# A change to a kernel

A Trainium2 kernel in raw Bass. Each change is traced through the code before it is run; then its result is given, and at the end why.

## The inputs

From the reference program:

~~~python
kernel_name = 'mk_conv_seq_d1_conv_nchw256_1f5c59'
~~~

The reference program's inputs, by name, type and shape:

~~~text
x: float32 [16, 256, 128, 128]
L0_conv_w_in: float32 [16, 256]
L0_conv_w_out: float32 [256, 16]
~~~

## The kernel

This version passes the check below.

~~~python
from contextlib import ExitStack
import itertools
import math
import numpy as np
import concourse.bass as bass
from concourse import mybir
ALU = mybir.AluOpType
ACT = mybir.ActivationFunctionType
AX_X = mybir.AxisListType.X
F32 = mybir.dt.float32
BF16 = mybir.dt.bfloat16
FP8 = mybir.dt.float8e4
U32 = mybir.dt.uint32
P = 128
B, C, H, W = 16, 256, 128, 128
M = 16
NK = C // P
ROWS = 8
TILES = H // ROWS
SLOTS = 23
SPARE = SLOTS - TILES
GROUPS = 4
MG = M // GROUPS
HW_ = W // 2 + 1
NBINS = 180
BAND = 32
BANDS = P // BAND
PARTS = 3
AHEAD = 2
WARM_BEFORE = {10: 8, 11: 12, 12: 14, 13: 16, 14: 18, 15: 18}
PAIRS = 2 * TILES
BLOCKS = 4
BLOCK_TILES = TILES // BLOCKS
BROWS = H // BLOCKS
CHUNK = 4
ROWS_AT = {0: (1, 0), 1: (1, 1), 4: (2, 0), 5: (2, 1), 8: (3, 0), 9: (3, 1)}
ORDER = [(t + i, k) for t in range(0, TILES, 2) for k in range(NK) for i in range(2)]
ADDED = {pair: n + 1 for n, pair in enumerate(ORDER)}
FIRST_STORES = 6
NEEDED = max(ADDED[t, k] for t in range(TILES - SPARE) for k in range(NK))
HIGH_RATIO, ALPHA, BETA = 0.3, 1.2, 0.8
NEAR2 = 15.0 ** 2
FAR2 = 165.0 ** 2
GAIN_STEP = (ALPHA - BETA) / 2
GAIN_BASE = BETA / GAIN_STEP
REACH = -NEAR2 * FAR2
NOT_A_PEAK = 2.0 ** -8
def spectrum_tables():
    kh = np.arange(H)
    kw = np.arange(HW_)
    wrap = lambda k: (k + 64) % 128 - 64
    y = np.stack([wrap(kh)[:, None] + 0 * kw, wrap(-kh)[:, None] + 0 * kw])
    x = np.stack([wrap(kw) + 0 * kh[:, None], wrap(-kw) + 0 * kh[:, None]])
    f = np.float32
    theta64 = np.arctan2(y.astype(np.float64), x.astype(np.float64))
    theta = (np.degrees(theta64 + math.pi) - 0.5).astype(f)
    high = np.sqrt((y * y + x * x).astype(f)) > f(HIGH_RATIO * 64)
    degrees = np.round(np.degrees(theta64 + math.pi) % 180.0, 9) % 180.0
    bins = np.clip(np.ceil(degrees) - 1, 0, NBINS - 1).astype(np.int64)
    bins = (bins + NBINS // 2) % NBINS
    bins[0][~high[0]] = -1
    bins[1][~high[1] | (x[0] == 0) | (x[0] == -64)] = -1
    assert abs(ALPHA - 1 - (1 - BETA)) < 1e-12
    reach = np.where(high[0], REACH, np.array([-1e30, 1e30])[:, None, None]).astype(f)
    to_columns = lambda a: np.ascontiguousarray(a.transpose(1, 0, 2))
    return to_columns(theta), to_columns(bins.astype(f)), to_columns(reach)
def column_tiers():
    bins = spectrum_tables()[1]
    tiers = []
    for first, end in itertools.pairwise((0, 20, 31, 42, 53, HW_)):
        reached = bins[:, :, first:end]
        reached = reached[reached >= 0]
        lo, hi = (0, NBINS) if first == 0 else (int(reached.min()), int(reached.max()) + 1)
        tiers.append((first, end, lo, hi))
    return tiers
def row_order():
    h = np.arange(H // 2).reshape(BLOCKS // 2, 2, BANDS, CHUNK)
    return h.transpose(0, 3, 2, 1).reshape(-1)
def transform_tables():
    n = np.arange(P)
    turn = 2 * math.pi / P
    cos = np.cos(turn * (np.outer(n, n) % P))
    sin = np.sin(turn * (np.outer(n, n) % P))
    fold_cos = np.cos(turn * (n[:64, None] + 0.5) * n)
    fold_sin = np.sin(turn * (n[:64, None] + 0.5) * n)
    re_rows = np.concatenate([2 * cos[1:64], cos[0:1]]) / P
    im_rows = np.concatenate([cos[64:65], -2 * sin[1:64]]) / P
    tables = {
        "cos_sin_cos_w": np.concatenate([cos[:, :HW_], -sin[:, :HW_], -cos[:, :HW_]], axis=1) / P,
        "fold": np.concatenate([fold_cos, fold_sin]),
        "back_h": np.concatenate([fold_cos.T[:, row_order()], fold_sin.T[:, row_order()]], axis=1),
        "back_w": GAIN_STEP * np.concatenate([re_rows, im_rows]),
        "sine_back_w": GAIN_STEP * np.concatenate([im_rows[1:], im_rows[0:1], -re_rows[63:], -re_rows[:63]]),
        "late_sine_back_w": -GAIN_STEP * np.concatenate([im_rows[1:], im_rows[0:1], -re_rows[63:], -re_rows[:63]]),
        "ident": np.eye(P),
        "gather": ((n % BAND < PARTS) * (1.0 / M / 4))[:, None],
    }
    ends = np.cumsum([a.shape[1] for a in tables.values()])
    places = {name: slice(int(end) - a.shape[1], int(end)) for (name, a), end in zip(tables.items(), ends)}
    return np.concatenate(list(tables.values()), axis=1).astype(np.float32), places
def spectral_filter(nc, x, w_in_t, w_out_t, mats, theta, bins, bin_numbers, reach, out):
    tiers = column_tiers()
    onehot_len = sum((end - first) * (hi - lo) for first, end, lo, hi in tiers)
    x_tiles = x.rearrange("b (k p) (t r) w -> b t p k (r w)", k=NK, r=ROWS)
    out_tiles = out.rearrange("b (k p) (t r) w -> b t p k (r w)", k=NK, r=ROWS)
    with ExitStack() as ctx:
        def sb(name, shape, dt=F32):
            return ctx.enter_context(nc.sbuf_tensor(name, shape, dt))
        def sem(name):
            return ctx.enter_context(nc.semaphore(name))
        xs = sb("x_slots", [P, SLOTS, NK, ROWS * W])
        mats_sb = sb("mats_sb", [P, mats.shape[1]])
        w_in_sb = sb("w_in_sb", [P, NK, BAND])
        w_out_sb = sb("w_out_sb", [P, 2, C])
        theta_sb = sb("theta_sb", [P, 2, HW_])
        onehot_sb = sb("onehot_sb", [P, onehot_len], FP8)
        first_bins = sb("first_column_bins", [P, NBINS], BF16)
        by_tier, at = [], 0
        free_slots = xs[:, TILES:SLOTS].rearrange("p s k n -> p (s k n)")
        neg_onehot = free_slots.bitcast(BF16)[:, 0:onehot_len]
        for first, end, lo, hi in tiers:
            n = (end - first) * (hi - lo)
            by_tier.append([a[:, at:at + n].rearrange("p (k b) -> p k b", k=end - first)
                            for a in (onehot_sb[:], neg_onehot)])
            at += n
        tables_at = (SPARE - 1) * NK * ROWS * W
        bins_sb = free_slots[:, tables_at:tables_at + 2 * HW_].rearrange("p (s k) -> p s k", s=2)
        numbers_sb = free_slots[:, tables_at + 256:tables_at + 256 + NBINS]
        reach_sb = sb("reach_sb", [P, 2, HW_])
        image = sb("image", [P, 2 * M * HW_])
        xt = image[:, 32:32 + M * H].rearrange("p (m h) -> p m h", m=M)
        half_done = image[:].rearrange("p (m c k) -> p m c k", m=M, c=2)
        late_rows = sb("late_rows", [P, M, ROWS])
        spectrum = sb("spectrum", [P, M, 2 * HW_])
        pc = sb("projected", [P, 2 * W])
        energy = pc[:, 0:NBINS]
        GW = MG * HW_
        room = sb("room", [P, 2 * 512])
        y_sb = [room[:, 512 * s:512 * s + 512] for s in range(2)]
        parts = sb("magnitude_parts", [P, PARTS * HW_ + BAND - PARTS], BF16)
        small = sb("small", [P, 4])
        top = sb("top", [P, 8])
        top_at = sb("top_at", [P, 8], U32)
        matrix = {name: mats_sb[:, columns] for name, columns in transform_tables()[1].items()}
        turned = spectrum[:].rearrange("p m k -> p (m k)")[:, 0:H * M]
        by_mode = turned.rearrange("p (h m) -> p m h", m=M)
        turned_rows = turned.rearrange("p (d b i n) -> p d b i n", d=2, b=BLOCKS // 2, i=CHUNK)
        squares = [image[:, g * 2 * GW:(g + 1) * 2 * GW].rearrange("p (c n) -> p c n", c=2) for g in range(GROUPS)]
        roots = [squares[g][:, 0] for g in range(GROUPS)]
        rest = room[:, 0:HW_]
        es = room[:, 68:250]
        level = room[:, 252:432]
        mask = room[:, 436:616]
        vals = room[:, 620:800]
        dist = room[:, 0:260].rearrange("p (n s k) -> p n s k", n=2, s=2)
        near = room[:, 264:394].rearrange("p (s k) -> p s k", s=2)
        inside = room[:, 396:526].rearrange("p (s k) -> p s k", s=2)
        gain = room[:, 528:528 + HW_]
        ps = ctx.enter_context(nc.psum_tensor("ps", [P, 8, 512], F32))
        expanded = [ps[:, 2 * n:2 * n + 2, :] for n in range(3)]
        pj = ps[:, 6, 0:2 * W]
        tr = ps[:, 6, 2 * W:4 * W].rearrange("p (r n) -> p r n", r=2)
        yp = ps[:, 7, :].rearrange("p (i n) -> p i n", i=CHUNK)
        half = [ps[:, 2 * g:2 * g + 2, 0:GW] for g in range(GROUPS)]
        back_h = [ps[:, g, :].rearrange("p (m n) -> p m n", m=MG) for g in range(GROUPS)]
        spec = [ps[:, 2 * g:2 * g + 2, 0:GW].rearrange("p c (m k) -> p c m k", m=MG) for g in range(GROUPS)]
        mag_sums = ps[:, 0, 0:HW_]
        e_bands = ps[:, 2, 0:NBINS]
        es_ps = ps[:, 1, 0:NBINS]
        tables_in = sem("tables_in")
        cleared = sem("cleared")
        x_loaded = [sem(f"x_loaded{s}") for s in range(SLOTS)]
        slot_free = [sem(f"slot_free{s}") for s in range(SLOTS)]
        projected = sem("projected_ready")
        pc_copied = sem("projected_copied")
        transposed = sem("transposed")
        xt_written = sem("projected_t_written")
        y_ready = sem("y_ready")
        y_copied = sem("y_copied")
        ex_ready = sem("expanded_ready")
        added = sem("added")
        folded = sem("folded")
        u_ready = sem("u_ready")
        u_copied = sem("u_copied")
        z_ready = sem("z_ready")
        z_copied = sem("z_copied")
        squared = sem("squared")
        squares_added = sem("squares_added")
        rooted = sem("rooted")
        modes_summed = sem("modes_summed")
        parts_ready = sem("parts_ready")
        energy_ready = sem("energy_ready")
        energy_copied = sem("energy_copied")
        bcast_ready = sem("bcast_ready")
        gained = sem("gained")
        v_ready = sem("v_ready")
        v_copied = sem("v_copied")
        vec = sem("vector_step")
        N_TABLES = 6 + 2 * BANDS
        class Batch:
            def __init__(self, number):
                self.number = number
            def at(self, per_batch, n):
                return per_batch * self.number + n
            def slot(self, t):
                return (TILES * self.number + t) % SLOTS
            def loads(self, t):
                return (TILES * self.number + t) // SLOTS + 1
            def freed(self, t):
                slot = self.slot(t)
                uses = (TILES * self.number + t) // SLOTS
                return 16 * (NK * uses + (1 if slot >= TILES else 0))
            def before(self):
                return Batch(self.number - 1)
        def batches(step):
            for number in range(B):
                step(Batch(number))
        block = ctx.enter_context(nc.Block())
        @block.sync
        def _(sp):
            sp.wait_ge(cleared, 2)
            sp.dma_start(w_in_sb[:, :, 0:M], w_in_t.rearrange("(k p) m -> p k m", k=NK)).then_inc(tables_in, 16)
            sp.dma_start(mats_sb[:], mats).then_inc(tables_in, 16)
            def load(b, t):
                slot = b.slot(t)
                if b.freed(t) > 0:
                    sp.wait_ge(slot_free[slot], b.freed(t))
                sp.dma_start(xs[:, slot], x_tiles[b.number, t]).then_inc(x_loaded[slot], 16)
            def store(b, n):
                t, k = ORDER[n]
                slot = b.slot(t)
                sp.wait_ge(added, b.at(PAIRS, n + 1))
                sp.dma_start(out_tiles[b.number, t][:, k], xs[:, slot, k]).then_inc(slot_free[slot], 16)
            def step(b):
                issued = 0
                for t in range(TILES):
                    if b.number > 0 and t >= SPARE:
                        due = min(FIRST_STORES + NK * (t - SPARE), NEEDED)
                        for n in range(issued, due):
                            store(b.before(), n)
                        issued = due
                    load(b, t)
                    if b.number == 0 and t == 0:
                        for n in range(2 * BANDS):
                            sp.dma_start(w_out_sb[M * n:M * n + M, n % 2, :], w_out_t).then_inc(tables_in, 16)
                        sp.dma_start(theta_sb[:], theta).then_inc(tables_in, 16)
                        sp.dma_start(bins_sb, bins).then_inc(tables_in, 16)
                        sp.dma_start(numbers_sb, bin_numbers).then_inc(tables_in, 16)
                        sp.dma_start(reach_sb[:], reach).then_inc(tables_in, 16)
                if b.number > 0:
                    for n in range(issued, PAIRS):
                        store(b.before(), n)
            batches(step)
            for n in range(PAIRS):
                store(Batch(B - 1), n)
            for slot in range(SLOTS):
                total = len(range(slot, B * TILES, SLOTS))
                sp.wait_ge(slot_free[slot], 16 * (NK * total + (1 if slot >= TILES else 0)))
        @block.tensor
        def _(pe):
            idle = matrix["ident"].bitcast(BF16)
            def project(b, t):
                pe.wait_ge(x_loaded[b.slot(t)], b.loads(t) * 16)
                if t >= 1:
                    pe.wait_ge(xt_written, b.at(TILES, t))
                for k in range(NK):
                    for j in range(BANDS):
                        rows = j if t < TILES // 2 else BANDS - 1 - j
                        mm = nc.tensor.matmul(pj[BAND * j:BAND * j + BAND, :], w_in_sb[:, k, :],
                                              xs[:, b.slot(t), k, 2 * W * rows:2 * W * rows + 2 * W],
                                              start=(k == 0), stop=(k == NK - 1),
                                              tile_position=(0, BAND * j), skip_group_check=True)
                mm.then_inc(projected, 1)
            def turn_tile(b, t):
                pe.wait_ge(pc_copied, b.at(TILES, t + 1))
                for r in range(2):
                    to = r if t < TILES // 2 else 1 - r
                    mm = nc.tensor.transpose(tr[:, to, :], pc[:, W * r:W * r + W], matrix["ident"])
                mm.then_inc(transposed, 1)
            def keep_warm(products, bank=7):
                for _ in range(products):
                    nc.tensor.matmul(ps[:, bank, 0:C], idle[:, 0:P], idle, start=True, stop=True,
                                     skip_group_check=True)
            def filter_rows(b, block, part):
                if part == 0:
                    if block == 0:
                        pe.wait_ge(v_copied, b.at(GROUPS, GROUPS))
                    else:
                        pe.wait_ge(y_copied, b.at(BLOCKS, block))
                late = block >= BLOCKS // 2
                half_block = BLOCKS - 1 - block if late else block
                for i in range(CHUNK // 2 * part, CHUNK // 2 * part + CHUNK // 2):
                    rows = CHUNK - 1 - i if late else i
                    for sine in range(2):
                        table = matrix["back_w" if not sine else "late_sine_back_w" if late else "sine_back_w"]
                        mm = nc.tensor.matmul(yp[:, i, :], turned_rows[:, sine, half_block, rows, :], table,
                                              start=(sine == 0), stop=(sine == 1), skip_group_check=True)
                if part == 1:
                    mm.then_inc(y_ready, 1)
            def expand(b, s):
                block = ORDER[2 * s][0] // BLOCK_TILES
                pe.wait_ge(y_copied, b.at(BLOCKS, block + 1))
                if s > 0:
                    pe.wait_ge(added, b.at(PAIRS, 2 * s - 1))
                for n in (2 * s, 2 * s + 1):
                    t, k = ORDER[n]
                    for i in range(2):
                        chunk = 2 * (t % BLOCK_TILES) + i
                        stands = 2 * BANDS - 1 - chunk if block >= BLOCKS // 2 else chunk
                        g, e = stands % BANDS, stands // BANDS
                        rows = slice(BAND * g, BAND * g + BAND)
                        mm = nc.tensor.matmul(expanded[n % 3][:, i, :], w_out_sb[rows, e, P * k:P * k + P],
                                              y_sb[block % 2][rows, :], start=True, stop=True,
                                              tile_position=(BAND * g, 0), skip_group_check=True)
                    mm.then_inc(ex_ready, 1)
            def stream(old, new):
                if old:
                    keep_warm(10, 5)
                    filter_rows(old, 0, 0)
                    filter_rows(old, 0, 1)
                    keep_warm(5, 5)
                ahead = AHEAD if old else 0
                for s in range(TILES + 1 if new else TILES):
                    if old and s < TILES:
                        expand(old, s)
                    if new and ahead <= s - 1:
                        turn_tile(new, s - 1)
                    if old and s in ROWS_AT:
                        filter_rows(old, *ROWS_AT[s])
                    if new and ahead <= s < TILES:
                        if s in WARM_BEFORE:
                            if old:
                                pe.wait_ge(y_copied, old.at(BLOCKS, BLOCKS))
                            keep_warm(WARM_BEFORE[s])
                        project(new, s)
                if new:
                    keep_warm(4)
            def transform(b):
                pe.wait_ge(folded, b.at(TILES // 2, TILES // 2))
                if b.number > 0:
                    pe.wait_ge(added, b.at(PAIRS, 0))
                for g in range(GROUPS):
                    for m in range(MG):
                        place = slice(2 * HW_ * (m % 2), 2 * HW_ * (m % 2) + 2 * HW_)
                        for d in range(2):
                            table = matrix["cos_sin_cos_w"][:, HW_ * d:HW_ * d + 2 * HW_]
                            mm = nc.tensor.matmul(half[g][64 * d:64 * d + 64, m // 2, place],
                                                  xt[:, MG * g + m, 64 * d:64 * d + 64], table,
                                                  start=True, stop=True, tile_position=(0, 64 * d),
                                                  skip_group_check=True)
                    mm.then_inc(u_ready, 1)
                for g in range(GROUPS):
                    pe.wait_ge(u_copied, b.at(GROUPS, g + 1))
                    for c in range(2):
                        mm = nc.tensor.matmul(spec[g][:, c], matrix["fold"], half_done[:, MG * g:MG * g + MG, c, :],
                                              start=True, stop=True, skip_group_check=True)
                    mm.then_inc(z_ready, 1)
            def sum_modes(b):
                pe.wait_ge(z_copied, b.at(2 * GROUPS, 2))
                for g in range(GROUPS):
                    pe.wait_ge(rooted, b.at(GROUPS, g + 1))
                    for m in range(MG):
                        mm = nc.tensor.matmul(mag_sums, matrix["ident"], roots[g][:, HW_ * m:HW_ * m + HW_],
                                              start=(g == 0 and m == 0), stop=(g == GROUPS - 1 and m == MG - 1),
                                              skip_group_check=True)
                    mm.then_inc(modes_summed, 1)
            def sum_bins(b):
                if b.number == 0:
                    pe.wait_ge(slot_free[SLOTS - 1], 16)
                pe.wait_ge(parts_ready, b.at(1, 1))
                columns = [(first + i, lo, hi, table[:, i]) for (first, end, lo, hi), (table, _) in
                           zip(tiers, by_tier) for i in range(end - first)]
                for k, lo, hi, counts in columns:
                    j = k % BANDS
                    mm = nc.tensor.matmul(e_bands[BAND * j:BAND * j + BAND, lo:hi],
                                          parts[:, PARTS * k:PARTS * k + BAND],
                                          counts if k else first_bins[:],
                                          start=(k < BANDS), stop=(k >= HW_ - BANDS),
                                          tile_position=(0, BAND * j), skip_group_check=True)
                mm.then_inc(energy_ready, 1)
                keep_warm(3, 3)
                pe.wait_ge(energy_copied, b.at(2, 2))
                everywhere = matrix["gather"].to_broadcast([P, P])
                for n, shift in enumerate((0, 0, 1, -1)):
                    to = slice(max(shift, 0), NBINS + min(shift, 0))
                    of = slice(max(-shift, 0), NBINS + min(-shift, 0))
                    mm = nc.tensor.matmul(es_ps[:, to], everywhere, energy[:, of],
                                          start=(n == 0), stop=(n == 3), skip_group_check=True)
                mm.then_inc(bcast_ready, 1)
                pe.wait_ge(z_copied, b.at(2 * GROUPS, 2 * GROUPS))
            def back(b):
                for g in range(GROUPS):
                    pe.wait_ge(gained, b.at(GROUPS, g + 1))
                    for m in range(MG):
                        mm = nc.tensor.matmul(back_h[g][:, m, :], spectrum[:, MG * g + m, 1:1 + P], matrix["back_h"],
                                              start=True, stop=True, skip_group_check=True)
                    mm.then_inc(v_ready, 1)
            def step(b):
                if b.number > 0:
                    for t in range(AHEAD):
                        project(b, t)
                        keep_warm(4)
                        turn_tile(b, t)
                        keep_warm(6)
                    keep_warm(2)
                    back(b.before())
                stream(b.before() if b.number > 0 else None, b)
                transform(b)
                sum_modes(b)
                keep_warm(6, 1)
                sum_bins(b)
            pe.wait_ge(cleared, 2)
            pe.wait_ge(tables_in, 16 * N_TABLES)
            batches(step)
            back(Batch(B - 1))
            stream(Batch(B - 1), None)
        @block.scalar
        def _(act):
            def copy_projected(b, t):
                act.wait_ge(projected, b.at(TILES, t + 1))
                nc.scalar.copy(pc[:], pj).then_inc(pc_copied, 1)
            def write_turned(b, t):
                act.wait_ge(transposed, b.at(TILES, t + 1))
                if t > TILES // 2:
                    act.wait_ge(folded, b.at(TILES // 2, t - TILES // 2))
                to = xt[:, :, ROWS * t:ROWS * t + ROWS] if t < TILES // 2 else late_rows[:]
                rows = to.rearrange("p m (j r) -> p r j m", r=2)
                src = tr.rearrange("p r (j m) -> p r j m", j=BANDS)[:, :, :, 0:M]
                nc.scalar.copy(rows, src).then_inc(xt_written, 1)
            def copy_rows(b, block):
                act.wait_ge(y_ready, b.at(BLOCKS, block + 1))
                if block >= 2:
                    act.wait_ge(ex_ready, b.at(PAIRS, 2 * BLOCK_TILES * (block - 1)))
                nc.scalar.copy(y_sb[block % 2].rearrange("p (i n) -> p i n", i=CHUNK), yp).then_inc(y_copied, 1)
            def stream(old, new):
                if old:
                    copy_rows(old, 0)
                ahead = AHEAD if old else 0
                for s in range(TILES + 1 if new else TILES):
                    if new and ahead <= s - 1:
                        write_turned(new, s - 1)
                    if old and s in ROWS_AT and ROWS_AT[s][1] == 1:
                        copy_rows(old, ROWS_AT[s][0])
                    if new and ahead <= s < TILES:
                        copy_projected(new, s)
            def transform(b):
                for g in range(GROUPS):
                    act.wait_ge(u_ready, b.at(GROUPS, g + 1))
                    to = half_done[:, MG * g:MG * g + MG].rearrange("p (i m) c k -> p i (m c k)", i=2)
                    nc.scalar.copy(to, half[g]).then_inc(u_copied, 1)
                def square(g):
                    act.wait_ge(z_ready, b.at(GROUPS, g + 1))
                    for c in (1, 0):
                        nc.scalar.activation(squares[g][:, c].rearrange("p (m k) -> p m k", m=MG),
                                             spec[g][:, c], ACT.Square).then_inc(squared, 1)
                def root(g):
                    act.wait_ge(squares_added, b.at(GROUPS, g + 1))
                    nc.scalar.activation(roots[g], squares[g][:, 0], ACT.Sqrt).then_inc(rooted, 1)
                square(0)
                square(1)
                for g in range(2, GROUPS):
                    root(g - 2)
                    square(g)
                root(GROUPS - 2)
                root(GROUPS - 1)
            def copy_energy(b):
                act.wait_ge(energy_ready, b.at(1, 1))
                n = NBINS // 2
                nc.scalar.copy(energy[:, 0:n], e_bands[:, n:NBINS]).then_inc(energy_copied, 1)
                nc.scalar.copy(energy[:, n:NBINS], e_bands[:, 0:n]).then_inc(energy_copied, 1)
            def back(b):
                act.wait_ge(v_ready, b.at(GROUPS, GROUPS))
                for g in range(2):
                    nc.scalar.copy(by_mode[:, MG * g:MG * g + MG, :], back_h[g]).then_inc(v_copied, 1)
            def step(b):
                if b.number > 0:
                    for t in range(AHEAD):
                        copy_projected(b, t)
                        write_turned(b, t)
                    back(b.before())
                stream(b.before() if b.number > 0 else None, b)
                transform(b)
                copy_energy(b)
            nc.scalar.preload_act_table(ACT.Sqrt)
            batches(step)
            back(Batch(B - 1))
            stream(Batch(B - 1), None)
        @block.vector
        def _(dve):
            nc.vector.memset(w_in_sb[:], 0.0).then_inc(cleared, 1)
            nc.vector.memset(w_out_sb[:], 0.0).then_inc(cleared, 1)
            nc.vector.memset(parts[:], 0.0).then_inc(vec, 1)
            nc.vector.memset(small[:], 0.0).then_inc(vec, 1)
            dve.wait_ge(vec, 2)
            dve.wait_ge(tables_in, 16 * N_TABLES)
            for (first, end, lo, hi), (k_bins, neg_bins) in zip(tiers, by_tier):
                shape = [P, end - first, hi - lo]
                numbers = numbers_sb[:, None, lo:hi].to_broadcast(shape)
                for s, to in enumerate((k_bins, neg_bins)):
                    nc.vector.tensor_tensor(to, numbers, bins_sb[:, s, first:end, None].to_broadcast(shape),
                                            ALU.is_equal, saturate=False).then_inc(vec, 1)
            first_only = 2 + 2 * len(tiers)
            dve.wait_ge(vec, first_only)
            nc.vector.tensor_tensor(onehot_sb[:], onehot_sb[:], neg_onehot,
                                    ALU.add, saturate=False).then_inc(vec, 1)
            SETUP = first_only + 1
            dve.wait_ge(vec, SETUP)
            for i in range(SPARE):
                some = slice(NBINS * i // SPARE, NBINS * (i + 1) // SPARE)
                nc.vector.tensor_copy(first_bins[:, some], onehot_sb[:, some]).then_inc(slot_free[TILES + i], 16)
            STEPS = 22
            def stream(old, new):
                def fold(t):
                    dve.wait_ge(xt_written, new.at(TILES, t + 1))
                    h = ROWS * (TILES - 1 - t)
                    upper = xt[:, :, h:h + ROWS]
                    nc.vector.tensor_tensor(xt[:, :, 64 + h:64 + h + ROWS], upper, late_rows[:], ALU.subtract)
                    nc.vector.tensor_tensor(upper, upper, late_rows[:], ALU.add).then_inc(folded, 1)
                def add(n):
                    dve.wait_ge(ex_ready, old.at(PAIRS, n + 1))
                    t, k = ORDER[n]
                    rows = xs[:, old.slot(t), k, :].rearrange("p (i n) -> p i n", i=2)
                    nc.vector.tensor_tensor(rows, expanded[n % 3], rows, ALU.add).then_inc(added, 1)
                for s in range(TILES + 1 if new else TILES):
                    if old and s < TILES:
                        add(2 * s)
                        add(2 * s + 1)
                    if new and TILES // 2 <= s - 1:
                        fold(s - 1)
            def copy_spectrum(g):
                for c in range(2):
                    nc.vector.tensor_copy(spectrum[:, MG * g:MG * g + MG, HW_ * c:HW_ * c + HW_],
                                          spec[g][:, c]).then_inc(z_copied, 1)
            def transform(b):
                def add_squares(g):
                    dve.wait_ge(squared, b.at(2 * GROUPS, 2 * g + 2))
                    nc.vector.tensor_tensor(squares[g][:, 0], squares[g][:, 0], squares[g][:, 1],
                                            ALU.add).then_inc(squares_added, 1)
                for g in range(GROUPS):
                    add_squares(g)
                    if g < GROUPS - 2:
                        copy_spectrum(g)
            def direct(b):
                taken = [0]
                def note(ins):
                    taken[0] += 1
                    ins.then_inc(vec, 1)
                def settle():
                    dve.wait_ge(vec, b.at(STEPS, SETUP + taken[0]))
                def link(ins):
                    note(ins)
                    settle()
                dve.wait_ge(modes_summed, b.at(GROUPS, GROUPS))
                part = parts[:, 0:PARTS * HW_].rearrange("p (k i) -> p i k", i=PARTS)
                link(nc.vector.tensor_copy(part[:, 0], mag_sums))
                link(nc.vector.tensor_tensor(rest, mag_sums, part[:, 0], ALU.subtract))
                link(nc.vector.tensor_copy(part[:, 1], rest))
                nc.vector.tensor_tensor(part[:, 2], rest, part[:, 1], ALU.subtract).then_inc(parts_ready, 1)
                for g in range(GROUPS - 2, GROUPS):
                    copy_spectrum(g)
                dve.wait_ge(bcast_ready, b.at(1, 1))
                note(nc.vector.tensor_copy(es[:, 0:1], es_ps[:, NBINS - 1:NBINS]))
                note(nc.vector.tensor_copy(es[:, 181:182], es_ps[:, 0:1]))
                link(nc.vector.tensor_tensor_reduce(out=es[:, 1:181], in0=es_ps,
                                                    in1=small[:, 3:4].to_broadcast([P, NBINS]), scale=1.0,
                                                    scalar=0.0, op0=ALU.add, op1=ALU.add, accum_out=small[:, 0:1]))
                note(nc.vector.tensor_scalar(small[:, 1:2], small[:, 0:1], 1.0 / NBINS, None, ALU.mult))
                link(nc.vector.tensor_tensor(level, es[:, 0:180], es[:, 2:182], ALU.max))
                link(nc.vector.scalar_tensor_tensor(out=mask, in0=level, scalar=small[:, 1:2], in1=es[:, 1:181],
                                                    op0=ALU.max, op1=ALU.is_lt))
                link(nc.vector.scalar_tensor_tensor(out=vals, in0=mask, scalar=NOT_A_PEAK, in1=es[:, 1:181],
                                                    op0=ALU.max, op1=ALU.mult))
                link(nc.vector.max(top[:], vals))
                note(nc.vector.tensor_scalar(small[:, 2:3], top[:, 1:2], small[:, 1:2], -1e30, ALU.is_le, ALU.mult))
                link(nc.vector.max_index(top_at[:], top[:], vals))
                note(nc.vector.tensor_scalar(dist[:, 0], theta_sb[:], top_at[:, 0:1], None, ALU.subtract))
                link(nc.vector.tensor_scalar(dist[:, 1], theta_sb[:], top_at[:, 1:2], None, ALU.subtract))
                link(nc.vector.tensor_tensor(dist, dist, dist, ALU.mult))
                link(nc.vector.scalar_tensor_tensor(out=dist, in0=dist, scalar=NEAR2 + FAR2, in1=dist,
                                                    op0=ALU.subtract, op1=ALU.mult))
                link(nc.vector.scalar_tensor_tensor(out=near, in0=dist[:, 1], scalar=small[:, 2:3], in1=dist[:, 0],
                                                    op0=ALU.add, op1=ALU.max))
                link(nc.vector.tensor_tensor(inside, near, reach_sb[:], ALU.is_ge))
                link(nc.vector.scalar_tensor_tensor(out=gain, in0=inside[:, 0], scalar=GAIN_BASE, in1=inside[:, 1],
                                                    op0=ALU.add, op1=ALU.add))
                ends = spectrum[:].rearrange("p m (c k) -> p m c k", c=2)[:, :, :, 0:HW_:HW_ - 1]
                note(nc.vector.tensor_tensor(ends, ends,
                                             gain[:, None, None, 0:HW_:HW_ - 1].to_broadcast([P, M, 2, 2]), ALU.mult))
                ends_scaled = taken[0]
                re_0, re_64, im_0, im_64 = (spectrum[:, :, k] for k in (0, HW_ - 1, HW_, 2 * HW_ - 1))
                for g in range(GROUPS):
                    modes = slice(MG * g, MG * g + MG)
                    between = spectrum[:, modes, :].rearrange("p m (c k) -> p m c k", c=2)[:, :, :, 1:HW_ - 1]
                    ins = nc.vector.tensor_tensor(between, between,
                                                  gain[:, None, None, 1:HW_ - 1].to_broadcast([P, MG, 2, HW_ - 2]),
                                                  ALU.mult)
                    if g > 0:
                        ins.then_inc(gained, 1)
                    else:
                        dve.wait_ge(vec, b.at(STEPS, SETUP + ends_scaled))
                        link(nc.vector.tensor_tensor(im_0, im_0, re_64, ALU.add))
                        nc.vector.tensor_tensor(re_64, re_0, im_64, ALU.subtract).then_inc(gained, 1)
                assert taken[0] == STEPS, taken[0]
                dve.wait_ge(v_ready, b.at(GROUPS, GROUPS))
                for g in range(2, GROUPS):
                    nc.vector.tensor_copy(by_mode[:, MG * g:MG * g + MG, :], back_h[g]).then_inc(v_copied, 1)
            def step(b):
                stream(b.before() if b.number > 0 else None, b)
                transform(b)
                direct(b)
            batches(step)
            stream(Batch(B - 1), None)
_INS = ["x", "w_in_t", "w_out_t", "mats", "theta", "bins", "bin_numbers", "reach"]
def kernel(x, L0_conv_w_in, L0_conv_w_out):
    import concourse.bacc as bacc
    from concourse.bass_utils import run_bass_kernel_spmd
    theta, bins, reach = spectrum_tables()
    bin_numbers = np.tile(np.arange(NBINS, dtype=np.float32), (P, 1))
    arrays = dict(zip(_INS, [
        np.ascontiguousarray(x), np.ascontiguousarray(np.asarray(L0_conv_w_in).T),
        np.ascontiguousarray(np.asarray(L0_conv_w_out).T), transform_tables()[0], theta, bins, bin_numbers,
        reach,
    ]))
    nc = bacc.Bacc("TRN2", target_bir_lowering=False, num_devices=1, dynamic_dma_scratch_size=1024)
    args = [nc.dram_tensor(f"in_{n}", a.shape, mybir.dt.from_np(a.dtype), kind="ExternalInput").ap()
            for n, a in arrays.items()]
    out = nc.dram_tensor("out_0", (B, C, H, W), F32, kind="ExternalOutput").ap()
    spectral_filter(nc, *args, out)
    r = run_bass_kernel_spmd(nc, [{f"in_{n}": a for n, a in arrays.items()}], core_ids=[0])
    return r.results[0]["out_0"]
~~~

## The check

Each version is built for the chip and then run in the instruction-level simulator with its race detector on. The run must end, and the outputs must be finite and agree with the reference within bounds. A version can fail by a data race, a semaphore race, a deadlock, NaN or inf, wrong values, a read of memory that it has not written, or a refusal by the build. The simulator fills memory that was never written with NaN and refuses most reads of bytes that still belong to an earlier tile.

## Change 1, to the kernel above

~~~diff
--- before.py
+++ after.py
@@ -29,11 +29,11 @@
 AHEAD = 2
 WARM_BEFORE = {10: 8, 11: 12, 12: 14, 13: 16, 14: 18, 15: 18}
 PAIRS = 2 * TILES
-BLOCKS = 4
+BLOCKS = 8
 BLOCK_TILES = TILES // BLOCKS
 BROWS = H // BLOCKS
-CHUNK = 4
-ROWS_AT = {0: (1, 0), 1: (1, 1), 4: (2, 0), 5: (2, 1), 8: (3, 0), 9: (3, 1)}
+CHUNK = 2
+ROWS_AT = {BLOCK_TILES * (block - 1): block for block in range(1, BLOCKS)}
 ORDER = [(t + i, k) for t in range(0, TILES, 2) for k in range(NK) for i in range(2)]
 ADDED = {pair: n + 1 for n, pair in enumerate(ORDER)}
 FIRST_STORES = 6
@@ -74,8 +74,8 @@
         tiers.append((first, end, lo, hi))
     return tiers
 def row_order():
-    h = np.arange(H // 2).reshape(BLOCKS // 2, 2, BANDS, CHUNK)
-    return h.transpose(0, 3, 2, 1).reshape(-1)
+    h = np.arange(H // 2).reshape(BLOCKS // 2, BANDS, 2, CHUNK)
+    return h.transpose(0, 3, 1, 2).reshape(-1)
 def transform_tables():
     n = np.arange(P)
     turn = 2 * math.pi / P
@@ -136,7 +136,7 @@
         energy = pc[:, 0:NBINS]
         GW = MG * HW_
         room = sb("room", [P, 2 * 512])
-        y_sb = [room[:, 512 * s:512 * s + 512] for s in range(2)]
+        y_sb = [room[:, 256 * s:256 * s + 256] for s in range(4)]
         parts = sb("magnitude_parts", [P, PARTS * HW_ + BAND - PARTS], BF16)
         small = sb("small", [P, 4])
         top = sb("top", [P, 8])
@@ -160,7 +160,7 @@
         expanded = [ps[:, 2 * n:2 * n + 2, :] for n in range(3)]
         pj = ps[:, 6, 0:2 * W]
         tr = ps[:, 6, 2 * W:4 * W].rearrange("p (r n) -> p r n", r=2)
-        yp = ps[:, 7, :].rearrange("p (i n) -> p i n", i=CHUNK)
+        yp = ps[:, 7, 0:CHUNK * W].rearrange("p (i n) -> p i n", i=CHUNK)
         half = [ps[:, 2 * g:2 * g + 2, 0:GW] for g in range(GROUPS)]
         back_h = [ps[:, g, :].rearrange("p (m n) -> p m n", m=MG) for g in range(GROUPS)]
         spec = [ps[:, 2 * g:2 * g + 2, 0:GW].rearrange("p c (m k) -> p c m k", m=MG) for g in range(GROUPS)]
@@ -281,43 +281,44 @@
                 for _ in range(products):
                     nc.tensor.matmul(ps[:, bank, 0:C], idle[:, 0:P], idle, start=True, stop=True,
                                      skip_group_check=True)
-            def filter_rows(b, block, part):
-                if part == 0:
-                    if block == 0:
-                        pe.wait_ge(v_copied, b.at(GROUPS, GROUPS))
-                    else:
-                        pe.wait_ge(y_copied, b.at(BLOCKS, block))
+            def filter_rows(b, block):
+                if block == 0:
+                    pe.wait_ge(v_copied, b.at(GROUPS, GROUPS))
+                else:
+                    pe.wait_ge(y_copied, b.at(BLOCKS, block))
                 late = block >= BLOCKS // 2
                 half_block = BLOCKS - 1 - block if late else block
-                for i in range(CHUNK // 2 * part, CHUNK // 2 * part + CHUNK // 2):
+                for i in range(CHUNK):
                     rows = CHUNK - 1 - i if late else i
                     for sine in range(2):
                         table = matrix["back_w" if not sine else "late_sine_back_w" if late else "sine_back_w"]
                         mm = nc.tensor.matmul(yp[:, i, :], turned_rows[:, sine, half_block, rows, :], table,
                                               start=(sine == 0), stop=(sine == 1), skip_group_check=True)
-                if part == 1:
-                    mm.then_inc(y_ready, 1)
+                mm.then_inc(y_ready, 1)
             def expand(b, s):
-                block = ORDER[2 * s][0] // BLOCK_TILES
+                block = s // BLOCK_TILES
                 pe.wait_ge(y_copied, b.at(BLOCKS, block + 1))
                 if s > 0:
                     pe.wait_ge(added, b.at(PAIRS, 2 * s - 1))
-                for n in (2 * s, 2 * s + 1):
-                    t, k = ORDER[n]
-                    for i in range(2):
-                        chunk = 2 * (t % BLOCK_TILES) + i
-                        stands = 2 * BANDS - 1 - chunk if block >= BLOCKS // 2 else chunk
-                        g, e = stands % BANDS, stands // BANDS
-                        rows = slice(BAND * g, BAND * g + BAND)
-                        mm = nc.tensor.matmul(expanded[n % 3][:, i, :], w_out_sb[rows, e, P * k:P * k + P],
-                                              y_sb[block % 2][rows, :], start=True, stop=True,
-                                              tile_position=(BAND * g, 0), skip_group_check=True)
-                    mm.then_inc(ex_ready, 1)
+                for half in range(2):
+                    for n in (2 * s, 2 * s + 1):
+                        t, k = ORDER[n]
+                        for bank in range(2):
+                            chunk = BANDS * (t % BLOCK_TILES) + 2 * bank + half
+                            stands = 2 * BANDS - 1 - chunk if block >= BLOCKS // 2 else chunk
+                            g, e = divmod(stands, 2)
+                            rows = slice(BAND * g, BAND * g + BAND)
+                            columns = slice(CHUNK * W * half, CHUNK * W * half + CHUNK * W)
+                            mm = nc.tensor.matmul(expanded[n % 3][:, bank, columns],
+                                                  w_out_sb[rows, e, P * k:P * k + P], y_sb[block % 4][rows, :],
+                                                  start=True, stop=True, tile_position=(BAND * g, 0),
+                                                  skip_group_check=True)
+                        if half == 1:
+                            mm.then_inc(ex_ready, 1)
             def stream(old, new):
                 if old:
                     keep_warm(10, 5)
-                    filter_rows(old, 0, 0)
-                    filter_rows(old, 0, 1)
+                    filter_rows(old, 0)
                     keep_warm(5, 5)
                 ahead = AHEAD if old else 0
                 for s in range(TILES + 1 if new else TILES):
@@ -326,12 +327,11 @@
                     if new and ahead <= s - 1:
                         turn_tile(new, s - 1)
                     if old and s in ROWS_AT:
-                        filter_rows(old, *ROWS_AT[s])
+                        filter_rows(old, ROWS_AT[s])
                     if new and ahead <= s < TILES:
                         if s in WARM_BEFORE:
-                            if old:
-                                pe.wait_ge(y_copied, old.at(BLOCKS, BLOCKS))
-                            keep_warm(WARM_BEFORE[s])
+                            pe.wait_ge(xt_written, new.at(TILES, s))
+                            keep_warm(WARM_BEFORE[s], 6)
                         project(new, s)
                 if new:
                     keep_warm(4)
@@ -429,9 +429,9 @@
                 nc.scalar.copy(rows, src).then_inc(xt_written, 1)
             def copy_rows(b, block):
                 act.wait_ge(y_ready, b.at(BLOCKS, block + 1))
-                if block >= 2:
-                    act.wait_ge(ex_ready, b.at(PAIRS, 2 * BLOCK_TILES * (block - 1)))
-                nc.scalar.copy(y_sb[block % 2].rearrange("p (i n) -> p i n", i=CHUNK), yp).then_inc(y_copied, 1)
+                if block >= 4:
+                    act.wait_ge(ex_ready, b.at(PAIRS, NK * BLOCK_TILES * (block - 3)))
+                nc.scalar.copy(y_sb[block % 4].rearrange("p (i n) -> p i n", i=CHUNK), yp).then_inc(y_copied, 1)
             def stream(old, new):
                 if old:
                     copy_rows(old, 0)
@@ -439,8 +439,8 @@
                 for s in range(TILES + 1 if new else TILES):
                     if new and ahead <= s - 1:
                         write_turned(new, s - 1)
-                    if old and s in ROWS_AT and ROWS_AT[s][1] == 1:
-                        copy_rows(old, ROWS_AT[s][0])
+                    if old and s in ROWS_AT:
+                        copy_rows(old, ROWS_AT[s])
                     if new and ahead <= s < TILES:
                         copy_projected(new, s)
             def transform(b):
~~~

### Trace

1. The diff, in order.
- Constants: `BLOCKS = 8`, so `BLOCK_TILES` = 2. `CHUNK = 2`. `ROWS_AT` becomes {0:1, 2:2, 4:3, 6:4, 8:5, 10:6, 12:7}.
- `row_order`: the column order of the `back_h` table.
- `y_sb`: four 256-column views of `room` instead of two of 512.
- `yp`: PSUM bank 7, columns 0:256.
- `filter_rows`: one part per block, one `y_ready` increment.
- `expand`: four 256-column matmuls per n, with `half` outermost and new `g, e`.
- `stream` on PE: the new calls. Warm-up goes to bank 6 behind an `xt_written` wait, and the `y_copied` wait for all blocks goes.
- `copy_rows` on ACT: `block % 4`, and an `ex_ready` wait from block 4 on.
- ACT `stream`: one copy per entry of `ROWS_AT`.

2. Do the shapes split? `turned` has 2048 columns. `"p (d b i n) -> p d b i n"` with d=2, b=4, i=2 gives n=128, matching the 128 output partitions. `back_h` still has 64+64 columns, since 4·4·2·2 = 64. `yp` is 2×128 and `y_sb[block % 4]` is 256 columns, also 2×128. The four views end at 1024, the width of `room`. All fit.

3. Which row stands where? `reshape(4, BANDS, 2, CHUNK)` means h = 16·block + 4·band + 2·e + i. After `transpose(0, 3, 1, 2)` the order is block, i, band, e. With 16 modes per row, n = (2·band + e)·16 + m. The y value of chunk c therefore stands on partitions 16c to 16c+15, with c = 2·band + e. `w_out_sb[M * n:M * n + M, n % 2, :]` puts weights on partitions 16n in plane n%2, and the rest is zero from the memset. `g, e = divmod(stands, 2)` picks rows 32g..32g+31 and plane e, hence partitions 32g+16e = 16·stands. Consistent.

4. Tile rows: a tile holds 8 rows and each bank of `expanded` holds 4. `chunk = BANDS * (t % BLOCK_TILES) + 2 * bank + half` goes to columns 256·half of that bank. For t=1, bank=1, half=1 the chunk is 7, block rows 14 and 15, which are tile rows 6 and 7, at bank 1 columns 256:512. For a late block, row 16·block + 2·chunk + i mirrors to 127 minus it = 16(7−block) + 2(7−chunk) + (1−i). The code uses `BLOCKS - 1 - block`, `2 * BANDS - 1 - chunk` and `CHUNK - 1 - i`. All three agree.

5. Block per s: ORDER[0..3] = (0,0),(1,0),(0,1),(1,1), so s=0,1 serve tiles 0,1. s=2 starts tile 2, and s=15 handles tiles 14,15. `block = s // BLOCK_TILES` gives 0,0,1,...,7, the same as the tile index over 2.

6. Two matmuls now write one bank of `expanded`; do they come from different row tiles? The Trainium skill's PSUM page says two TensorE writes from different row tiles of one tiling mode into one bank × quadrant at once collide. For the two halves, stands are 2x and 2x+1 in early blocks, and 7−2x and 6−2x in late ones. Halving gives x for both, and 3−x for both. So each bank sees a single `tile_position` row, for t=0, bank=0 (g=0) and for late t=1, bank=1 (g=0) alike. `start=True` on the second clears bits but not data (same page), and nothing accumulates there. No collision arises.

7. When may DVE read? `ex_ready` is raised at `half == 1` after `bank` 1. In program order: half 0 of 2s, half 0 of 2s+1, half 1 of 2s (increment), half 1 of 2s+1 (increment). Matmuls complete in program order by the TensorE page, so count n+1 covers all four matmuls of n. Meanwhile PE writes the next n, in the other bank pair. Reuse: at s, n=2s takes the banks of add 2s−3 and n=2s+1 those of add 2s−2. `wait_ge(added, 2s-1)` covers adds 0..2s−2. At s=15 the count 29 covers add 28, as required.

8. Is `y_sb` overwritten too early? Block 4 takes the buffer of block 0, whose reads are n=0..3. The wait is NK·2·1 = 4. Block 5 waits for 8, and block 7 for 16 against reads n=12..15 of block 3. Exact. Blocks 0 to 3 have no such wait. Their prior readers are the previous batch's expansions, all passed by DVE's `ex_ready` waits in `add`. Next come the `direct` scratch values in `room`, whose last use is `gain`. The chain `gained` → `v_ready` → `v_copied` → `y_ready` lies before every `copy_rows`. The views at 512 and 768 lie in the former `y_sb[1]`, reached by the same chain. Conversely, DVE's next `rest` write follows `ex_ready` for all 32 pairs.

9. Bank 7: `filter_rows` for block k waits for `y_copied` k, so ACT has read the previous rows. The final `keep_warm(4)` still writes bank 7. With `old`, `expand` at s=14 waits for `y_copied` 8, so the last read is over. The removed all-blocks wait guarded bank 7 warm-ups, which have left that bank.

10. Bank 6: `keep_warm(WARM_BEFORE[s], 6)` writes columns 0:256, the whole of `pj`, on all partitions. Could live `pj` or `tr` data be hit, or ACT be reading the bank? At s=10, `xt_written` ≥ 10 means ACT has finished `write_turned` of tile 9, the last reader of `tr`. `pc_copied` 10 was already taken by `turn_tile(9)`, so `pj` is consumed too. The next ACT read of the bank waits for `projected` 11, raised after `project(10)`, whose k=0 matmuls restart every quadrant. DVE does not read bank 6 in `stream`. In batch 0 the same wait holds, since tile s−1 was turned first. At s=15 the count is 15, likewise met.

11. Deadlock? PE at s=2: `expand` needs `y_copied` 2, made by ACT at s=0 from PE's block 1 at s=0. PE block 2 needs `y_copied` 2, then ACT copies it before `copy_projected(2)`. PE at s=12: block 7 needs `y_copied` 7 from ACT at s=10. ACT's copy of block 7 needs `ex_ready` 16, reached at s=7. ACT `write_turned(11)` needs `folded` 3, from DVE iteration 11 after adds up to 23, fed by expansion 11. PE's new wait for `xt_written` 12 depends on those and on `turn_tile(11)`, which PE issues before it. With `new` None the loop reaches s=15 and the same entries apply. Every wait points backward.

12. Spectrum reads now last until s=12. The next writer is `copy_spectrum`, behind `z_ready`, issued by PE after the stream. Name `half` in `expand` is local to that function, so `transform` keeps its list.

13. Forecast: the layout, the counts and the bank sharing all close. The riskiest new accesses are the two half-bank writes of `expanded`, closed by `g, e = divmod(stands, 2)` giving both the same row tile, and the bank 6 warm-up, closed by `pe.wait_ge(xt_written, new.at(TILES, s))`. A pass is expected.

Verdict before the run: it passes the check (chance of passing: 93 in 100).

### Result

The version passed the check. It also gave the right result on a Trainium2 chip.

## Why change 1 passed

A near version failed with a data race:

~~~text
PsumBankConflict: PSUM bank conflict (core 0): PE WRITE(ps) and the earlier PE WRITE(ps) both use PSUM bank 0, partitions 0-31, and nothing orders them: the earlier instruction is PE instruction #462 and engine PE is only synchronized with PE instructions through #456. PSUM collision: two Tensor Engine matmuls from different row tiles (stationary operands at SBUF partitions 0 and 32, tiling mode 32x128) write the same PSUM bank quadrant (partitions 0-127 and 0-127) without ordering. The PE array runs different row tiles of one tiling mode concurrently; on trn2 this is NRT error 1004 (PSUM_COLLISION) at 4 or more fp32 columns per matmul and silently wrong sums at 1-2 columns.
[cut]
~~~

From that version to this one (the hunks that bear on the fault; 2 others are left out):

~~~diff
--- before.py
+++ after.py
@@ -75,6 +75,6 @@
     return tiers
 def row_order():
-    h = np.arange(H // 2).reshape(BLOCKS // 2, 2, BANDS, CHUNK)
-    return h.transpose(0, 3, 2, 1).reshape(-1)
+    h = np.arange(H // 2).reshape(BLOCKS // 2, BANDS, 2, CHUNK)
+    return h.transpose(0, 3, 1, 2).reshape(-1)
 def transform_tables():
     n = np.arange(P)
@@ -296,23 +296,23 @@
                                               start=(sine == 0), stop=(sine == 1), skip_group_check=True)
                 mm.then_inc(y_ready, 1)
-            def expand(b, t):
-                block = t // BLOCK_TILES
+            def expand(b, s):
+                block = s // BLOCK_TILES
                 pe.wait_ge(y_copied, b.at(BLOCKS, block + 1))
-                if t > 0:
-                    pe.wait_ge(added, b.at(PAIRS, NK * t - 1))
-                for turn in range(2):
-                    for k in range(NK):
+                if s > 0:
+                    pe.wait_ge(added, b.at(PAIRS, 2 * s - 1))
+                for half in range(2):
+                    for n in (2 * s, 2 * s + 1):
+                        t, k = ORDER[n]
                         for bank in range(2):
-                            part = 2 * bank + (turn + k) % 2
-                            chunk = BANDS * (t % BLOCK_TILES) + part
+                            chunk = BANDS * (t % BLOCK_TILES) + 2 * bank + half
                             stands = 2 * BANDS - 1 - chunk if block >= BLOCKS // 2 else chunk
-                            g, e = stands % BANDS, stands // BANDS
+                            g, e = divmod(stands, 2)
                             rows = slice(BAND * g, BAND * g + BAND)
-                            columns = slice(256 * (part % 2), 256 * (part % 2) + 256)
-                            mm = nc.tensor.matmul(expanded[(NK * t + k) % 3][:, bank, columns],
+                            columns = slice(CHUNK * W * half, CHUNK * W * half + CHUNK * W)
+                            mm = nc.tensor.matmul(expanded[n % 3][:, bank, columns],
                                                   w_out_sb[rows, e, P * k:P * k + P], y_sb[block % 4][rows, :],
                                                   start=True, stop=True, tile_position=(BAND * g, 0),
                                                   skip_group_check=True)
-                        if turn == 1:
+                        if half == 1:
                             mm.then_inc(ex_ready, 1)
             def stream(old, new):
~~~

It could most easily have broken in `expand`, where two 256-column matmuls now write each bank of `expanded`. With x = 2·(t % 2) + bank, the two halves have `stands` 2x and 2x+1 in early blocks, or 7−2x and 6−2x in late ones. `g, e = divmod(stands, 2)` gives both halves g = x, or g = 3−x, so each bank fill comes from one row tile. The paired change in `row_order` (`BANDS, 2, CHUNK`, transposed `0, 3, 1, 2`) puts the y chunks on those partitions.

The near version used `g, e = stands % BANDS, stands // BANDS`. For t=0, bank 0, parts 0 and 1 gave g = 0 and g = 1: SBUF partitions 0 and 32 into PSUM bank 0, with no wait between them. That fits the message's "stationary operands at SBUF partitions 0 and 32"; this is likely the named pair, since the message does not map #462 to a loop trip.

The rule comes from the message and from the Trainium skill's PSUM page: different row tiles of one tiling mode may not write one bank × quadrant at once. Reuse of a bank by a later n is ordered by `pe.wait_ge(added, b.at(PAIRS, 2 * s - 1))`.

The trace in hindsight. Step 6 decided it: it raised the row-tile question and closed it with the halved `stands` values, the point at which the near version failed. Steps 3 and 4 support it by showing that the data stand where the new `g, e` read them. The recount agrees: wait 29 at s=15 covers add 28, block 7 waits for `ex_ready` 16, and `write_turned(11)` needs `folded` 3. The simulator pass settles the counts and the bank 6 warm-up for the checker; the separate chip run gave the right result.

To carry over. When one PSUM bank fill is split into several row-tiled matmuls, compute the stationary operand's start partition for each piece, early and mirrored blocks alike, and check that all unsynchronized pieces in a bank × quadrant share one row tile. If they differ and run in one tiling mode, PE program order does not protect them.
